# First full version of the fused layer: tanh recurrence, output projection and norms, then a sorted top-2 mixture of experts, in hand-synchronised Bass

A Trainium2 kernel in raw Bass, reviewed for correctness before it was run.

## The reference

~~~python
import numpy as np
import jax
import jax.numpy as jnp
def _softmax(x, axis=-1):
    return jax.nn.softmax(x, axis=axis)
def _gelu(x):
    return jax.nn.gelu(x, approximate=True)
def _silu(x):
    return jax.nn.silu(x)
def _sigmoid(x):
    return jax.nn.sigmoid(x)
def _layernorm(x, axis=-1, eps=1e-05):
    m = jnp.mean(x, axis=axis, keepdims=True)
    v = jnp.var(x, axis=axis, keepdims=True)
    return (x - m) / jnp.sqrt(v + eps)
def _scatter_add(tgt, idx, src, axis=0):
    return tgt.at[idx].add(src)
def _segment_sum(src, seg, n):
    return jax.ops.segment_sum(src, seg, n)
kernel_name = 'mk_sandwich_d1_jaxref_r8_8ca1ba'
def setup_inputs(seed: int=0):
    np.random.seed(seed)
    _w = jnp.asarray
    def _L0_attn_setup():
        import jax, jax.numpy as jnp
        import numpy as np
        key = jax.random.key(seed)
        k1, k2, k3, k4 = jax.random.split(key, 4)
        B, S, D_in, D_state, D_out = (8, 256, 128, 128, 128)
        x = jax.random.normal(k1, (B, S, D_in), dtype=jnp.float32)
        A = jax.random.uniform(k2, (D_state,), dtype=jnp.float32) * 0.1
        B_w = jax.random.uniform(k3, (D_state, D_in), dtype=jnp.float32, minval=-0.01, maxval=0.01)
        bound = 1.0 / np.sqrt(D_state)
        kw, kb = jax.random.split(k4)
        Wo = jax.random.uniform(kw, (D_out, D_state), dtype=jnp.float32, minval=-bound, maxval=bound)
        bo = jax.random.uniform(kb, (D_out,), dtype=jnp.float32, minval=-bound, maxval=bound)
        return {'x': x, 'A': A, 'B_w': B_w, 'Wo': Wo, 'bo': bo}
    _L0_attn_in = _L0_attn_setup()
    def _L0_ffn_setup():
        import jax, jax.numpy as jnp
        import numpy as np
        B, S, H = (2, 256, 128)
        E, I, K = (8, 512, 2)
        def _moe_forward(x, gate_w, wg, wu, wd):
            b, s, h = x.shape
            x_flat = x.reshape(-1, h)
            logits = x_flat @ gate_w.T
            top_v, top_i = jax.lax.top_k(logits, K)
            probs = jax.nn.softmax(top_v.astype(jnp.float32), axis=-1).astype(logits.dtype)
            one_hot = jax.nn.one_hot(top_i, E, dtype=probs.dtype)
            combine = jnp.einsum('tk,tke->et', probs, one_hot)
            def body(acc, ws):
                wge, wue, wde, we = ws
                hidden = jax.nn.silu(x_flat @ wge.T) * (x_flat @ wue.T)
                return (acc + we[:, None] * (hidden @ wde.T), None)
            out, _ = jax.lax.scan(body, jnp.zeros_like(x_flat), (wg, wu, wd, combine))
            return out.reshape(b, s, h)
        key = jax.random.key(seed)
        ks = jax.random.split(key, 5)
        scale_h = 1.0 / np.sqrt(H)
        scale_i = 1.0 / np.sqrt(I)
        x = jax.random.normal(ks[0], (B, S, H), dtype=jnp.float32)
        gate_w = jax.random.normal(ks[1], (E, H), dtype=jnp.float32) * scale_h
        wg = jax.random.normal(ks[2], (E, I, H), dtype=jnp.float32) * scale_h
        wu = jax.random.normal(ks[3], (E, I, H), dtype=jnp.float32) * scale_h
        wd = jax.random.normal(ks[4], (E, H, I), dtype=jnp.float32) * scale_i
        return {'x': x, 'gate_w': gate_w, 'wg': wg, 'wu': wu, 'wd': wd}
    _L0_ffn_in = _L0_ffn_setup()
    _d = {'L0_attn_x': _L0_attn_in['x'], 'L0_attn_A': _L0_attn_in['A'], 'L0_attn_B_w': _L0_attn_in['B_w'], 'L0_attn_Wo': _L0_attn_in['Wo'], 'L0_attn_bo': _L0_attn_in['bo'], 'L0_ffn_gate_w': _L0_ffn_in['gate_w'], 'L0_ffn_wg': _L0_ffn_in['wg'], 'L0_ffn_wu': _L0_ffn_in['wu'], 'L0_ffn_wd': _L0_ffn_in['wd']}
    _x0 = _d['L0_attn_x']
    _d['L0_attn_x'] = jax.random.normal(jax.random.fold_in(jax.random.key(seed), 1), (32, 256, 128), dtype=_x0.dtype)
    del _x0
    return _d
def reference(L0_attn_x, L0_attn_A, L0_attn_B_w, L0_attn_Wo, L0_attn_bo, L0_ffn_gate_w, L0_ffn_wg, L0_ffn_wu, L0_ffn_wd):
    def _L0_attn_ref(x, A, B_w, Wo, bo):
        import jax, jax.numpy as jnp
        import numpy as np
        Bsz = x.shape[0]
        D_state = A.shape[0]
        exp_decay = jnp.exp(-jnp.minimum(A, 10.0))
        Bx = jnp.einsum('bsi,ni->bsn', x, B_w)
        def step(state, bx_t):
            state = jnp.tanh(exp_decay * state + bx_t)
            return (state, state)
        init = jnp.zeros((Bsz, D_state), dtype=x.dtype)
        _, h = jax.lax.scan(step, init, jnp.swapaxes(Bx, 0, 1))
        h = jnp.swapaxes(h, 0, 1)
        out = jnp.einsum('bsn,on->bso', h, Wo) + bo
        return out
    def _L0_ffn_ref(x, gate_w, wg, wu, wd):
        import jax, jax.numpy as jnp
        import numpy as np
        B, S, H = (2, 256, 128)
        E, I, K = (8, 512, 2)
        def _moe_forward(x, gate_w, wg, wu, wd):
            b, s, h = x.shape
            x_flat = x.reshape(-1, h)
            logits = x_flat @ gate_w.T
            top_v, top_i = jax.lax.top_k(logits, K)
            probs = jax.nn.softmax(top_v.astype(jnp.float32), axis=-1).astype(logits.dtype)
            one_hot = jax.nn.one_hot(top_i, E, dtype=probs.dtype)
            combine = jnp.einsum('tk,tke->et', probs, one_hot)
            def body(acc, ws):
                wge, wue, wde, we = ws
                hidden = jax.nn.silu(x_flat @ wge.T) * (x_flat @ wue.T)
                return (acc + we[:, None] * (hidden @ wde.T), None)
            out, _ = jax.lax.scan(body, jnp.zeros_like(x_flat), (wg, wu, wd, combine))
            return out.reshape(b, s, h)
        return _moe_forward(x, gate_w, wg, wu, wd)
    x = L0_attn_x
    x = x + _layernorm(_L0_attn_ref(_layernorm(x, axis=-1), L0_attn_A, L0_attn_B_w, L0_attn_Wo, L0_attn_bo), axis=-1)
    x = x + _layernorm(_L0_ffn_ref(_layernorm(x, axis=-1), L0_ffn_gate_w, L0_ffn_wg, L0_ffn_wu, L0_ffn_wd), axis=-1)
    return x
_drawn_inputs = setup_inputs
def setup_inputs(seed=0):
    import zlib
    import numpy as np
    out = dict(_drawn_inputs(seed))
    spreads = {}
    factors = {}
    for name, (base, spread) in spreads.items():
        noise = np.random.default_rng([zlib.crc32(name.encode()), seed]).standard_normal(out[name].shape)
        drawn = base * np.exp(spread * noise) if base else spread * noise
        out[name] = jnp.asarray(drawn.astype(out[name].dtype))
    for name, factor in factors.items():
        out[name] = (out[name] * factor).astype(out[name].dtype)
    return out
~~~

## The kernel

A first version; none has passed the check yet.

The kernel keeps the 8192 tokens resident in SBUF, normalises and projects them, and runs the 256-step tanh recurrence in place. It then applies the output projection, both norms and the gate. Each token is scattered twice into a DRAM buffer sorted by expert. 136 tiles of 128 rows then run through the expert weights, using a high and low float32r split to keep precision. The two results per token are gathered back, mixed with the top-2 softmax, normalised and added to the residual. All ordering is by explicit semaphores, with double-buffered tiles indexed by `u`.

~~~python
from contextlib import ExitStack
import concourse.bass as bass
from concourse import mybir
F32 = mybir.dt.float32
F32R = mybir.dt.float32r
BF16 = mybir.dt.bfloat16
I32 = mybir.dt.int32
U32 = mybir.dt.uint32
ALU = mybir.AluOpType
ACT = mybir.ActivationFunctionType
AX = mybir.AxisListType
P = 128
EPS = 1e-5
def wait_for(eng, sem, value):
    if isinstance(value, int) and value <= 0:
        return
    eng.wait_ge(sem, value)
def wait_apart(eng, settled, sem, value):
    if not isinstance(value, int):
        value = eng.snap(value)
    eng.wait_ge(settled, 1)
    eng.wait_ge(sem, value)
def in_pairs(eng, lo, hi, step):
    if lo == 0:
        step(0, 0)
        step(1, 1)
        lo = 2
    if lo < hi:
        with eng.Fori(lo // 2, hi // 2) as i:
            step(2 * i, 0)
            step(2 * i + 1, 1)
def build(nc, x, A, B_w, Wo, bo, gate_w, wg, wu, wd, out):
    NB, S, D = x.shape
    E, I, _ = wg.shape
    TPT = P // NB
    NT = S // TPT
    GT = 4
    NG = NT // GT
    NCH = 4
    GPC = NG // NCH
    IC = I // P
    NTOK = NT * P
    CAP = NTOK + P
    MT = 2 * NTOK // P + E
    SPARE = E * CAP
    ROWS = SPARE + E * P
    assert D == P and NB * TPT == P and NG % 2 == 0 and MT % 2 == 0 and I == GT * P
    x_sorted = nc.dram_tensor("x_sorted", [ROWS, D], F32, kind="Internal").ap()
    y_sorted = nc.dram_tensor("y_sorted", [ROWS, D], F32, kind="Internal").ap()
    ctx = ExitStack()
    with ctx:
        def sb(name, shape, dt=F32):
            return ctx.enter_context(nc.sbuf_tensor(name, shape, dt))
        def sem(name):
            return ctx.enter_context(nc.semaphore(name))
        ps = ctx.enter_context(nc.psum_tensor("ps", [P, 8, 512], F32))
        X = sb("X", [P, NT, D])
        H = sb("H", [P, NT, P])
        wg_hi, wg_lo = sb("wg_hi", [P, E * I], F32R), sb("wg_lo", [P, E * I], F32R)
        wu_hi, wu_lo = sb("wu_hi", [P, E * I], F32R), sb("wu_lo", [P, E * I], F32R)
        wd_hi, wd_lo = sb("wd_hi", [P, E * I], F32R), sb("wd_lo", [P, E * I], F32R)
        ident = sb("ident", [P, P])
        below = sb("below", [P, P], BF16)
        ones_bf = sb("ones_bf", [P, P], BF16)
        ones_f = sb("ones_f", [P, P])
        below_f = sb("below_f", [E, E])
        half = sb("half", [P, GT])
        expert_id = sb("expert_id", [P, GT, E])
        expert_row = sb("expert_row", [P, GT, E])
        tile_no = sb("tile_no", [E, MT])
        ecol = sb("ecol", [E, 2])
        tail_row = sb("tail_row", [P, E])
        decay = sb("decay", [P, 1])
        a_col = sb("a_col", [P, 1])
        bo_row = sb("bo_row", [1, D])
        BwT, WoT = sb("BwT", [P, P]), sb("WoT", [P, P])
        gateT = sb("gateT", [P, E])
        small_w = sb("small_w", [P, 2, P])
        gate_in = sb("gate_in", [E, P])
        wstage = sb("wstage", [P, 2, 512])
        xT = sb("xT", [P, 2, 512])
        tmp = sb("tmp", [P, 2, 512])
        xh2 = sb("xh2", [P, 2, 512])
        hid = sb("hid", [P, 2, 512])
        hT_hi, hT_lo = sb("hT_hi", [P, 2, 512], F32R), sb("hT_lo", [P, 2, 512], F32R)
        xeT_hi, xeT_lo = sb("xeT_hi", [P, 2, P], F32R), sb("xeT_lo", [P, 2, P], F32R)
        y_out = sb("y_out", [P, 2, D])
        u_step = ps[:, 7, :]
        st = sb("st", [P, 2, GT, 6])
        mv = sb("mv", [P, 2, GT, 2])
        ve = sb("ve", [P, 2, GT])
        rs = sb("rs", [P, 2, GT])
        nmr = sb("nmr", [P, 2, GT])
        st2 = sb("st2", [P, 2, GT, 6])
        mv2 = sb("mv2", [P, 2, GT, 2])
        ve2 = sb("ve2", [P, 2, GT])
        rs2 = sb("rs2", [P, 2, GT])
        lg = sb("lg", [P, 2, GT, E])
        mx = sb("mx", [P, 2, GT, 8])
        mi = sb("mi", [P, 2, GT, 8], U32)
        oh = sb("oh", [P, 2, 2, GT, E])
        mem = sb("mem", [P, 2, GT, E], BF16)
        gsum = sb("gsum", [P, 2, E])
        msum = sb("msum", [P, 2, E], BF16)
        rank = sb("rank", [P, 2, GT, E])
        sel = sb("sel", [P, 2, 2, GT, E])
        pos = sb("pos", [P, 2, NT], I32)
        pos_w = sb("pos_w", [P, 2, 2, GT], I32)
        margin = sb("margin", [P, NT])
        th = sb("th", [P, NT])
        prob = sb("prob", [P, 2, NT])
        tail = sb("tail", [P, E], I32)
        cnt = sb("cnt", [E, 8])
        cnt_i = sb("cnt_i", [E, 2], I32)
        tb = sb("tb", [E, 4, MT])
        tiles = sb("tiles", [1, 2, MT], I32)
        zero = sb("zero", [P, D])
        x_in = [sem(f"x_in{c}") for c in range(NCH)]
        small_in, w_in0, w_in1 = sem("small_in"), sem("w_in0"), sem("w_in1")
        w_in = (w_in0, w_in1)
        pool_k, const_ok = sem("pool_k"), sem("const_ok")
        prep_t, prep_c = sem("prep_t"), sem("prep_c")
        w_t, w_hi_ok, w_lo_ok = sem("w_t"), sem("w_hi_ok"), sem("w_lo_ok")
        ln1_st, ln1_mv, ln1_ve, ln1_rs, ln1_x = (sem("ln1_" + n) for n in ("st", "mv", "ve", "rs", "x"))
        ln1_t, ln1_xT, bx_mm, bx_ok = sem("ln1_t"), sem("ln1_xT"), sem("bx_mm"), sem("bx_ok")
        u_ok, h_ok = sem("u_ok"), sem("h_ok")
        hs_ok, o_mm, o_st, o_mv, o_ve, o_rs, o_nm, o_n, x1_ok = (
            sem("o_" + n) for n in ("hs", "mm", "st", "mv", "ve", "rs", "nm", "n", "x1"))
        l2_st, l2_mv, l2_ve, l2_rs, l2_x, l2_t, l2_xT = (
            sem("l2_" + n) for n in ("st", "mv", "ve", "rs", "x", "t", "xT"))
        lg_mm, lg_ok, mx_ok, mi_ok, oh_ok, mem_ok, gs_ok, ms_ok = (
            sem(n) for n in ("lg_mm", "lg_ok", "mx_ok", "mi_ok", "oh_ok", "mem_ok", "gs_ok", "ms_ok"))
        rk_mm, rk_ok, sel_ok, pos_ok = (sem(n) for n in ("rk_mm", "rk_ok", "sel_ok", "pos_ok"))
        pos_kept, pos_back = sem("pos_kept"), sem("pos_back")
        scat = [sem("scat0"), sem("scat1")]
        fill_ok = sem("fill_ok")
        c_mm, c_ok, t_ok = sem("c_mm"), sem("c_ok"), sem("t_ok")
        tiles_mm, tiles_ok, tail_ok, tailed = sem("tiles_mm"), sem("tiles_ok"), sem("tail_ok"), sem("tailed")
        xe_in = [sem("xe_in0"), sem("xe_in1")]
        xe_t, xe_hi, xe_lo = sem("xe_t"), sem("xe_hi"), sem("xe_lo")
        gu_mm, silu_ok, hid_ok, hT_t, hT_hi_ok, hT_lo_ok = (
            sem(n) for n in ("gu_mm", "silu_ok", "hid_ok", "hT_t", "hT_hi_ok", "hT_lo_ok"))
        y_mm, y_ok = sem("y_mm"), sem("y_ok")
        y_st = [sem("y_st0"), sem("y_st1")]
        th_ok, pr_ok = sem("th_ok"), sem("pr_ok")
        gath = [sem("gath0"), sem("gath1")]
        f_a, f_b, f_st, f_mv, f_ve, f_rs, f_n, f_ok = (
            sem("f_" + n) for n in ("a", "b", "st", "mv", "ve", "rs", "n", "ok"))
        out_ok = [sem("out_ok0"), sem("out_ok1")]
        NW = 3 * E
        def tiles4(buf, u):
            return buf[:, u, :].rearrange("p (k d) -> p k d", k=GT)
        block = ctx.enter_context(nc.Block())
        @block.sync
        def _(sp):
            for c in range(NCH):
                for s in range(TPT):
                    sp.dma_start(X[s * NB:(s + 1) * NB, c * (NT // NCH):(c + 1) * (NT // NCH), :],
                                 x[:, c * (S // NCH) + s:(c + 1) * (S // NCH):TPT, :]).then_inc(x_in[c], 16)
                if c == 0:
                    sp.dma_start(small_w[:, 0, :], B_w).then_inc(small_in, 16)
                    sp.dma_start(small_w[:, 1, :], Wo).then_inc(small_in, 16)
                    sp.dma_start(gate_in[:], gate_w).then_inc(small_in, 16)
                    sp.dma_start(bo_row[:], bo.rearrange("(a d) -> a d", a=1)).then_inc(small_in, 16)
                    sp.dma_start(a_col[:], A.rearrange("(d a) -> d a", a=1)).then_inc(small_in, 16)
            for which, w in enumerate((wg, wu, wd)):
                def load(e, u, which=which, w=w):
                    n = which * E + e
                    wait_for(sp, w_t, n - 1)
                    if which < 2:
                        src = w[bass.ds(e, 1), :, :].rearrange("a (k p) d -> p (a k) d", p=P)
                    else:
                        src = w[bass.ds(e, 1), :, :].rearrange("a d (k i) -> d (a k) i", i=P)
                    sp.dma_start(tiles4(wstage, u), src).then_inc(w_in[u], 16)
                if which == 0:
                    load(0, 0)
                    load(1, 1)
                with sp.Fori(1 if which == 0 else 0, E // 2) as i:
                    load(2 * i, 0)
                    load(2 * i + 1, 1)
            sp.wait_ge(tiles_ok, 1)
            sp.wait_ge(tailed, 16 * E)
            sp.wait_ge(fill_ok, 16 * E)
            for u in range(2):
                sp.wait_ge(scat[u], 16 * 2 * GT * NG // 2)
            def rows_of(n):
                return sp.value_load(tiles[0:1, 0, bass.ds(n, 1)], min_val=0, max_val=ROWS - P)
            def load_rows(n, u):
                wait_for(sp, xe_t, n - 1)
                sp.dma_start(wstage[:, u, 0:D], x_sorted[bass.ds(rows_of(n), P), :]).then_inc(xe_in[u], 16)
            def store_rows(n, u):
                sp.wait_ge(y_ok, n + 1)
                sp.dma_start(y_sorted[bass.ds(rows_of(n), P), :], y_out[:, u, :]).then_inc(y_st[u], 16)
            load_rows(0, 0)
            load_rows(1, 1)
            with sp.Fori(1, MT // 2) as i:
                for u in range(2):
                    load_rows(2 * i + u, u)
                    store_rows(2 * i + u - 2, u)
            store_rows(MT - 2, 0)
            store_rows(MT - 1, 1)
            def store_out(g, u):
                sp.wait_ge(f_ok, g + 1)
                for s in range(TPT):
                    dst = out.rearrange("b (g t s) d -> g s b t d", t=GT, s=TPT)
                    sp.dma_start(dst[bass.ds(g, 1), s].rearrange("a b t d -> (a b) t d"),
                                 tiles4(tmp, u)[s * NB:(s + 1) * NB]).then_inc(out_ok[u], 16)
            in_pairs(sp, 0, NG, store_out)
            for u in range(2):
                sp.wait_ge(out_ok[u], 16 * TPT * NG // 2)
        @block.gpsimd
        def _(pool):
            pool.memset(ident[:], 0.0).then_inc(pool_k, 1)
            pool.memset(below[:], 0.0).then_inc(pool_k, 1)
            pool.memset(below_f[:], 0.0).then_inc(pool_k, 1)
            pool.memset(ones_bf[:], 1.0).then_inc(const_ok, 1)
            pool.memset(ones_f[:], 1.0).then_inc(const_ok, 1)
            pool.memset(half[:], -0.5).then_inc(const_ok, 1)
            pool.memset(zero[:], 0.0).then_inc(const_ok, 1)
            pool.memset(msum[:], 0.0).then_inc(const_ok, 1)
            pool.wait_ge(pool_k, 3)
            pool.affine_select(out=ident[:], in_=ident[:], compare_op=ALU.not_equal, fill=1.0, base=0,
                               pattern=[[-1, P]], channel_multiplier=1).then_inc(const_ok, 1)
            pool.affine_select(out=below[:], in_=below[:], compare_op=ALU.is_ge, fill=1.0, base=0,
                               pattern=[[-1, P]], channel_multiplier=1).then_inc(const_ok, 1)
            pool.affine_select(out=below_f[:], in_=below_f[:], compare_op=ALU.is_ge, fill=1.0, base=0,
                               pattern=[[-1, E]], channel_multiplier=1).then_inc(const_ok, 1)
            iota = dict(allow_small_or_imprecise_dtypes=True)
            pool.iota(expert_id[:], [[0, GT], [1, E]], base=0, channel_multiplier=0, **iota).then_inc(const_ok, 1)
            pool.iota(expert_row[:], [[0, GT], [CAP, E]], base=0, channel_multiplier=0, **iota).then_inc(const_ok, 1)
            pool.iota(tile_no[:], [[1, MT]], base=0, channel_multiplier=0, **iota).then_inc(const_ok, 1)
            pool.iota(ecol[:, 0:1], [[0, 1]], base=0, channel_multiplier=1, **iota).then_inc(const_ok, 1)
            pool.iota(ecol[:, 1:2], [[0, 1]], base=0, channel_multiplier=CAP, **iota).then_inc(const_ok, 1)
            pool.iota(tail_row[:], [[CAP, E]], base=0, channel_multiplier=1, **iota).then_inc(const_ok, 1)
            pool.wait_ge(const_ok, 14)
            for k in range(E):
                pool.dma_start(x_sorted[SPARE + k * P:SPARE + (k + 1) * P, :], zero[:]).then_inc(fill_ok, 16)
            def power(ve_, rs_, ready, done):
                def step(g, u):
                    pool.wait_ge(ready, g + 1)
                    pool.tensor_tensor(rs_[:, u, :], ve_[:, u, :], half[:], ALU.pow).then_inc(done, 1)
                return step
            in_pairs(pool, 0, NG, power(ve, rs, ln1_ve, ln1_rs))
            def route(g, u):
                pool.wait_ge(o_ve, g + 1)
                pool.tensor_tensor(rs[:, u, :], ve[:, u, :], half[:], ALU.pow).then_inc(o_rs, 1)
                pool.wait_ge(o_n, GT * g + GT)
                pool.tensor_tensor(X[:, bass.ds(GT * g, GT), :], X[:, bass.ds(GT * g, GT), :],
                                   tiles4(tmp, u), ALU.add).then_inc(x1_ok, 1)
                pool.wait_ge(l2_ve, g + 1)
                pool.tensor_tensor(rs2[:, u, :], ve2[:, u, :], half[:], ALU.pow).then_inc(l2_rs, 1)
                pool.wait_ge(pos_ok, g + 1)
                pool.tensor_copy(pos[:, :, bass.ds(GT * g, GT)], pos_w[:, u, :, :]).then_inc(pos_kept, 1)
                for k in range(GT):
                    for c in range(2):
                        pool.indirect_dma_start(
                            out=x_sorted, out_offset=bass.IndirectOffsetOnAxis(
                                ap=pos_w[:, u, c, k:k + 1], axis=0),
                            in_=xh2[:, u, k * P:(k + 1) * P], in_offset=None,
                            bounds_check=ROWS - 1, oob_is_err=False).then_inc(scat[u], 16)
            in_pairs(pool, 0, NG, route)
            pool.wait_ge(tail_ok, 1)
            for e in range(E):
                pool.indirect_dma_start(
                    out=x_sorted, out_offset=bass.IndirectOffsetOnAxis(ap=tail[:, e:e + 1], axis=0),
                    in_=zero[:], in_offset=None, bounds_check=ROWS - 1, oob_is_err=False).then_inc(tailed, 16)
            for u in range(2):
                pool.wait_ge(y_st[u], 16 * MT // 2)
                pool.wait_ge(scat[u], 16 * 2 * GT * NG // 2)
            pool.wait_ge(pos_kept, NG)
            def gather(g, u):
                wait_for(pool, f_b, GT * (g - 1))
                if not isinstance(g, int):
                    pool.wait_ge(gath[u], 8 * 2 * GT * (g - u))
                pool.tensor_copy(pos_w[:, u, :, :], pos[:, :, bass.ds(GT * g, GT)]).then_inc(pos_back, 1)
                wait_apart(pool, const_ok, pos_back, g + 1)
                for k in range(GT):
                    for c, buf in enumerate((xh2, hid)):
                        pool.indirect_dma_start(
                            out=buf[:, u, k * P:(k + 1) * P], out_offset=None, in_=y_sorted,
                            in_offset=bass.IndirectOffsetOnAxis(
                                ap=pos_w[:, u, c, k:k + 1], axis=0),
                            bounds_check=ROWS - 1, oob_is_err=False).then_inc(gath[u], 16)
                pool.wait_ge(f_ve, g + 1)
                pool.tensor_tensor(rs[:, u, :], ve[:, u, :], half[:], ALU.pow).then_inc(f_rs, 1)
            in_pairs(pool, 0, NG, gather)
        @block.tensor
        def _(pe):
            pe.wait_ge(const_ok, 14)
            pe.wait_ge(small_in, 16 * 5)
            pe.transpose(ps[:, 0, 0:P], small_w[:, 0, :], ident[:])
            pe.transpose(ps[:, 0, P:2 * P], small_w[:, 1, :], ident[:])
            pe.transpose(ps[:, 0, 2 * P:2 * P + E], gate_in[:], ident[0:E, 0:E]).then_inc(prep_t, 1)
            pe.wait_ge(prep_c, 4)
            def bx_group(g, u):
                pe.wait_ge(ln1_x, GT * g + GT)
                wait_for(pe, ln1_xT, g - 1)
                for k in range(GT):
                    last = pe.transpose(ps[:, u, k * P:(k + 1) * P], xT[:, u, k * P:(k + 1) * P], ident[:])
                last.then_inc(ln1_t, 1)
                pe.wait_ge(ln1_xT, g + 1)
                wait_for(pe, bx_ok, g - 1)
                pe.matmul(ps[:, 2 + u, :], BwT[:], tmp[:, u, :], start=True, stop=True).then_inc(bx_mm, 1)
            in_pairs(pe, 0, NG, bx_group)
            def weight(n, u, i):
                pe.wait_ge(w_in[u], 16 * i + 16)
                wait_for(pe, w_lo_ok, n - 1)
                for k in range(IC):
                    last = pe.transpose(ps[:, 4 + u, k * P:(k + 1) * P], wstage[:, u, k * P:(k + 1) * P], ident[:])
                last.then_inc(w_t, 1)
            weight(0, 0, 0)
            weight(1, 1, 0)
            with pe.Fori(1, NW // 2) as i:
                weight(2 * i, 0, i)
                weight(2 * i + 1, 1, i)
            def attend(g, u):
                pe.wait_ge(hs_ok, g + 1)
                wait_for(pe, o_n, GT * (g - 1))
                pe.matmul(tiles4(ps, 4 + u), ones_f[0:1, :],
                          bo_row[:].rearrange("a (k d) -> a k d", k=1).broadcast_to([1, GT, D]),
                          start=True, stop=False)
                for k in range(GT):
                    last = pe.matmul(ps[:, 4 + u, k * P:(k + 1) * P], hid[:, u, k * P:(k + 1) * P], WoT[:],
                                     start=False, stop=k == GT - 1)
                last.then_inc(o_mm, 1)
                pe.wait_ge(l2_x, GT * g + GT)
                wait_for(pe, l2_xT, g - 1)
                for k in range(GT):
                    last = pe.transpose(ps[:, u, k * P:(k + 1) * P], xh2[:, u, k * P:(k + 1) * P], ident[:])
                last.then_inc(l2_t, 1)
                pe.wait_ge(l2_xT, g + 1)
                wait_for(pe, lg_ok, g - 1)
                for k in range(GT):
                    last = pe.matmul(ps[:, 2 + u, k * E:(k + 1) * E], xT[:, u, k * P:(k + 1) * P], gateT[:],
                                     start=True, stop=True)
                last.then_inc(lg_mm, 1)
                pe.wait_ge(mem_ok, g + 1)
                wait_for(pe, ms_ok, g)
                wait_for(pe, rk_ok, g - 1)
                rk = ps[:, 6 + u, 0:GT * E].rearrange("p (k e) -> p k e", k=GT)
                pe.matmul(rk, below[:], mem[:, u, :, :], start=True, stop=False)
                pe.matmul(rk, ones_bf[:], msum[:, (1 - u):(2 - u), :].broadcast_to([P, GT, E]),
                          start=False, stop=False)
                for k in range(GT - 1):
                    last = pe.matmul(rk[:, k + 1:GT, :], ones_bf[:],
                                     mem[:, u, k:k + 1, :].broadcast_to([P, GT - 1 - k, E]),
                                     start=False, stop=k == GT - 2)
                last.then_inc(rk_mm, 1)
            in_pairs(pe, 0, NG, attend)
            pe.wait_ge(ms_ok, NG)
            pe.wait_ge(rk_ok, NG)
            pe.matmul(ps[0:E, 0, 0:1], msum[:, 1, :], ones_bf[:, 0:1], start=True, stop=True)
            pe.matmul(ps[:, 0, E:2 * E], ones_bf[:], msum[:, 1, :], start=True, stop=True).then_inc(c_mm, 1)
            pe.wait_ge(c_ok, 1)
            pe.matmul(ps[0:E, 1, 0:1], below_f[:], cnt[:, 1:2], start=True, stop=True)
            pe.matmul(ps[0:E, 1, 1:2], ones_f[0:E, 0:E], cnt[:, 1:2], start=True, stop=True).then_inc(c_mm, 1)
            pe.wait_ge(t_ok, 1)
            pe.matmul(ps[0:1, 2, 0:MT], ones_f[0:E, 0:1], tb[:, 2, :], start=True, stop=True)
            pe.matmul(ps[0:1, 3, 0:MT], ones_f[0:E, 0:1], tb[:, 3, :], start=True, stop=True).then_inc(tiles_mm, 1)
            pe.wait_ge(tiles_ok, 1)
            pe.wait_ge(w_lo_ok, NW)
            pe.wait_ge(w_hi_ok, NW)
            def t_x(n, u, i):
                pe.wait_ge(xe_in[u], 16 * i + 16)
                wait_for(pe, xe_hi, n)
                wait_for(pe, xe_lo, n)
                pe.transpose(ps[:, 6, 0:P], wstage[:, u, 0:P], ident[:]).then_inc(xe_t, 1)
            def gate_up(n, u):
                pe.wait_ge(xe_hi, n + 1)
                pe.wait_ge(xe_lo, n + 1)
                wait_for(pe, hid_ok, n - 1)
                e = pe.value_load(tiles[0:1, 1, bass.ds(n, 1)], min_val=0, max_val=E - 1)
                for b, hi, lo in ((0, wg_hi, wg_lo), (2, wu_hi, wu_lo)):
                    acc = ps[:, b + u, :]
                    pe.matmul(acc, xeT_hi[:, u, :], hi[:, bass.ds(e * I, I)], start=True, stop=False)
                    pe.matmul(acc, xeT_hi[:, u, :], lo[:, bass.ds(e * I, I)], start=False, stop=False)
                    last = pe.matmul(acc, xeT_lo[:, u, :], hi[:, bass.ds(e * I, I)], start=False, stop=True)
                last.then_inc(gu_mm, 1)
            def t_h(n, u):
                pe.wait_ge(hid_ok, n + 1)
                wait_for(pe, hT_hi_ok, n - 1)
                wait_for(pe, hT_lo_ok, n - 1)
                for k in range(IC):
                    last = pe.transpose(ps[:, 4 + u, k * P:(k + 1) * P], hid[:, u, k * P:(k + 1) * P], ident[:])
                last.then_inc(hT_t, 1)
            def down(n, u):
                pe.wait_ge(hT_hi_ok, n + 1)
                pe.wait_ge(hT_lo_ok, n + 1)
                wait_for(pe, y_ok, n)
                e = pe.value_load(tiles[0:1, 1, bass.ds(n, 1)], min_val=0, max_val=E - 1)
                for k in range(IC):
                    h, l = hT_hi[:, u, k * P:(k + 1) * P], hT_lo[:, u, k * P:(k + 1) * P]
                    pe.matmul(ps[:, 7, 0:D], h, wd_hi[:, bass.ds(e * I + k * P, P)], start=k == 0, stop=False)
                    pe.matmul(ps[:, 7, 0:D], h, wd_lo[:, bass.ds(e * I + k * P, P)], start=False, stop=False)
                    last = pe.matmul(ps[:, 7, 0:D], l, wd_hi[:, bass.ds(e * I + k * P, P)],
                                     start=False, stop=k == IC - 1)
                last.then_inc(y_mm, 1)
            t_x(0, 0, 0)
            gate_up(0, 0)
            t_x(1, 1, 0)
            gate_up(1, 1)
            t_h(0, 0)
            with pe.Fori(1, MT // 2) as i:
                for u in range(2):
                    n = 2 * i + u
                    t_x(n, u, i)
                    gate_up(n, u)
                    t_h(n - 1, 1 - u)
                    down(n - 2, u)
            t_h(MT - 1, 1)
            down(MT - 2, 0)
            down(MT - 1, 1)
        @block.scalar
        def _(act):
            act.wait_ge(prep_c, 4)
            act.activation(decay[:], a_col[:], ACT.Exp, scale=-1.0).then_inc(prep_c, 1)
            def bx_group(g, u):
                act.wait_ge(ln1_t, g + 1)
                wait_for(act, bx_mm, g - 1)
                act.copy(tmp[:, u, :], ps[:, u, :]).then_inc(ln1_xT, 1)
                act.wait_ge(bx_mm, g + 1)
                act.copy(H[:, bass.ds(GT * g, GT), :], tiles4(ps, 2 + u)).then_inc(bx_ok, 1)
            in_pairs(act, 0, NG, bx_group)
            for which, (hi) in enumerate((wg_hi, wu_hi, wd_hi)):
                def high(e, u, which=which, hi=hi):
                    act.wait_ge(w_t, which * E + e + 1)
                    act.copy(hi[:, bass.ds(e * I, I)], ps[:, 4 + u, :]).then_inc(w_hi_ok, 1)
                with act.Fori(0, E // 2) as i:
                    high(2 * i, 0)
                    high(2 * i + 1, 1)
            with act.Fori(0, S // 2) as i:
                for u in range(2):
                    act.wait_ge(u_ok, 2 * i + u + 1)
                    act.activation(H[:].rearrange("p t c -> p (t c)")[:, bass.ds((2 * i + u) * NB, NB)],
                                   ps[:, 6 + u, 0:NB], ACT.Tanh).then_inc(h_ok, 1)
            def attend(g, u):
                act.wait_ge(h_ok, TPT * GT * g + TPT * GT)
                wait_for(act, o_mm, g - 1)
                act.copy(tiles4(hid, u), H[:, bass.ds(GT * g, GT), :]).then_inc(hs_ok, 1)
                act.wait_ge(o_nm, g + 1)
                wait_for(act, x1_ok, g - 1)
                for k in range(GT):
                    act.activation(tmp[:, u, k * P:(k + 1) * P], ps[:, 4 + u, k * P:(k + 1) * P], ACT.Identity,
                                   bias=nmr[:, u, k:k + 1], scale=rs[:, u, k:k + 1]).then_inc(o_n, 1)
                act.wait_ge(l2_t, g + 1)
                wait_for(act, lg_mm, g - 1)
                act.copy(xT[:, u, :], ps[:, u, :]).then_inc(l2_xT, 1)
            in_pairs(act, 0, NG, attend)
            act.wait_ge(lg_ok, NG)
            act.wait_ge(mx_ok, GT * NG + NG)
            act.activation(th[:], margin[:], ACT.Tanh, scale=0.5).then_inc(th_ok, 1)
            def xe_high(n, u):
                act.wait_ge(xe_t, n + 1)
                wait_for(act, gu_mm, n - 1)
                act.copy(xeT_hi[:, u, :], ps[:, 6, 0:P]).then_inc(xe_hi, 1)
            def silu(n, u):
                act.wait_ge(gu_mm, n + 1)
                wait_for(act, hid_ok, n - 1)
                act.activation(tmp[:, u, :], ps[:, u, :], ACT.Silu).then_inc(silu_ok, 1)
            def hT_high(n, u):
                act.wait_ge(hT_t, n + 1)
                wait_for(act, y_mm, n - 1)
                act.copy(hT_hi[:, u, :], ps[:, 4 + u, :]).then_inc(hT_hi_ok, 1)
            xe_high(0, 0)
            silu(0, 0)
            xe_high(1, 1)
            silu(1, 1)
            hT_high(0, 0)
            with act.Fori(1, MT // 2) as i:
                for u in range(2):
                    n = 2 * i + u
                    xe_high(n, u)
                    silu(n, u)
                    hT_high(n - 1, 1 - u)
            hT_high(MT - 1, 1)
        @block.vector
        def _(dve):
            dve.wait_ge(small_in, 16 * 5)
            dve.tensor_scalar(a_col[:], a_col[:], 10.0, None, ALU.min).then_inc(prep_c, 1)
            dve.wait_ge(prep_t, 1)
            dve.tensor_copy(BwT[:], ps[:, 0, 0:P]).then_inc(prep_c, 1)
            dve.tensor_copy(WoT[:], ps[:, 0, P:2 * P]).then_inc(prep_c, 1)
            dve.tensor_copy(gateT[:], ps[:, 0, 2 * P:2 * P + E]).then_inc(prep_c, 1)
            def stats(src, g, st_, mv_, ve_, u, s_st, s_mv, s_ve):
                for k in range(GT):
                    dve.bn_stats(st_[:, u, k, :], src(k)).then_inc(s_st, 1)
                wait_apart(dve, const_ok, s_st, GT * g + GT)
                for k in range(GT):
                    dve.bn_aggr(mv_[:, u, k, :], st_[:, u, k, :]).then_inc(s_mv, 1)
                dve.wait_ge(s_mv, GT * g + GT)
                dve.tensor_scalar(ve_[:, u, :], mv_[:, u, :, 1], EPS, None, ALU.add).then_inc(s_ve, 1)
            def ln1(g, u):
                wait_for(dve, ln1_rs, g - 1)
                stats(lambda k: X[:, bass.ds(GT * g + k, 1), :], g, st, mv, ve, u, ln1_st, ln1_mv, ln1_ve)
                dve.wait_ge(ln1_rs, g + 1)
                wait_for(dve, ln1_t, g - 1)
                for k in range(GT):
                    dve.tensor_scalar(xT[:, u, k * P:(k + 1) * P], X[:, bass.ds(GT * g + k, 1), :],
                                      mv[:, u, k, 0:1], rs[:, u, k:k + 1],
                                      ALU.subtract, ALU.mult).then_inc(ln1_x, 1)
            for c in range(NCH):
                dve.wait_ge(x_in[c], 16 * TPT)
                in_pairs(dve, c * GPC, (c + 1) * GPC, ln1)
            for which, (hi, lo) in enumerate(((wg_hi, wg_lo), (wu_hi, wu_lo), (wd_hi, wd_lo))):
                def low(e, u, which=which, hi=hi, lo=lo):
                    dve.wait_ge(w_hi_ok, which * E + e + 1)
                    dve.tensor_tensor(lo[:, bass.ds(e * I, I)], ps[:, 4 + u, :],
                                      hi[:, bass.ds(e * I, I)].bitcast(F32), ALU.subtract).then_inc(w_lo_ok, 1)
                with dve.Fori(0, E // 2) as i:
                    low(2 * i, 0)
                    low(2 * i + 1, 1)
            Hf = H[:].rearrange("p t c -> p (t c)")
            dve.wait_ge(prep_c, 5)
            dve.wait_ge(bx_ok, NG)
            dve.tensor_copy(ps[:, 6, 0:NB], Hf[:, 0:NB]).then_inc(u_ok, 1)
            def linear(t, u):
                dve.wait_ge(h_ok, t)
                dve.scalar_tensor_tensor(out=ps[:, 6 + u, 0:NB], in0=Hf[:, bass.ds((t - 1) * NB, NB)],
                                         scalar=decay[:, 0:1], in1=Hf[:, bass.ds(t * NB, NB)],
                                         op0=ALU.mult, op1=ALU.add).then_inc(u_ok, 1)
            linear(1, 1)
            with dve.Fori(1, S // 2) as i:
                linear(2 * i, 0)
                linear(2 * i + 1, 1)
            def attend(g, u):
                dve.wait_ge(o_mm, g + 1)
                stats(lambda k: ps[:, 4 + u, k * P:(k + 1) * P], g, st, mv, ve, u, o_st, o_mv, o_ve)
                dve.wait_ge(o_rs, g + 1)
                dve.scalar_tensor_tensor(out=nmr[:, u, :], in0=mv[:, u, :, 0], scalar=-1.0, in1=rs[:, u, :],
                                         op0=ALU.mult, op1=ALU.mult).then_inc(o_nm, 1)
                dve.wait_ge(x1_ok, g + 1)
                stats(lambda k: X[:, bass.ds(GT * g + k, 1), :], g, st2, mv2, ve2, u, l2_st, l2_mv, l2_ve)
                dve.wait_ge(l2_rs, g + 1)
                if not isinstance(g, int):
                    dve.wait_ge(scat[u], 8 * 2 * GT * (g - u))
                for k in range(GT):
                    dve.tensor_scalar(xh2[:, u, k * P:(k + 1) * P], X[:, bass.ds(GT * g + k, 1), :],
                                      mv2[:, u, k, 0:1], rs2[:, u, k:k + 1],
                                      ALU.subtract, ALU.mult).then_inc(l2_x, 1)
                dve.wait_ge(lg_mm, g + 1)
                dve.tensor_copy(lg[:, u, :, :], ps[:, 2 + u, 0:GT * E].rearrange("p (k e) -> p k e", k=GT)
                                ).then_inc(lg_ok, 1)
                wait_apart(dve, const_ok, lg_ok, g + 1)
                for k in range(GT):
                    dve.max(out=mx[:, u, k, :], in_=lg[:, u, k, :]).then_inc(mx_ok, 1)
                wait_apart(dve, const_ok, mx_ok, (GT + 1) * g + GT)
                for k in range(GT):
                    dve.max_index(mi[:, u, k, :], mx[:, u, k, :], lg[:, u, k, :]).then_inc(mi_ok, 1)
                dve.tensor_tensor(margin[:, bass.ds(GT * g, GT)], mx[:, u, :, 0], mx[:, u, :, 1],
                                  ALU.subtract).then_inc(mx_ok, 1)
                dve.wait_ge(mi_ok, GT * g + GT)
                for c in range(2):
                    dve.tensor_tensor(oh[:, u, c, :, :], expert_id[:],
                                      mi[:, u, :, c:c + 1].broadcast_to([P, GT, E]),
                                      ALU.is_equal).then_inc(oh_ok, 1)
                dve.wait_ge(oh_ok, 2 * g + 2)
                dve.tensor_tensor(mem[:, u, :, :], oh[:, u, 0, :, :], oh[:, u, 1, :, :], ALU.add).then_inc(mem_ok, 1)
                dve.wait_ge(mem_ok, g + 1)
                dve.tensor_reduce(gsum[:, u, :], mem[:, u, :, :].rearrange("p k e -> p e k"), AX.X,
                                  ALU.add).then_inc(gs_ok, 1)
                dve.wait_ge(gs_ok, g + 1)
                wait_for(dve, ms_ok, g)
                wait_for(dve, rk_mm, g)
                dve.tensor_tensor(msum[:, u, :], gsum[:, u, :], msum[:, 1 - u, :], ALU.add).then_inc(ms_ok, 1)
                dve.wait_ge(rk_mm, g + 1)
                dve.tensor_tensor(rank[:, u, :, :], ps[:, 6 + u, 0:GT * E].rearrange("p (k e) -> p k e", k=GT),
                                  expert_row[:], ALU.add).then_inc(rk_ok, 1)
                dve.wait_ge(rk_ok, g + 1)
                for c in range(2):
                    dve.tensor_tensor(sel[:, u, c, :, :], oh[:, u, c, :, :], rank[:, u, :, :],
                                      ALU.mult).then_inc(sel_ok, 1)
                dve.wait_ge(sel_ok, 2 * g + 2)
                wait_for(dve, pos_kept, g - 1)
                with nc.allow_low_precision(reason="whole numbers below 2^24"):
                    dve.tensor_reduce(pos_w[:, u, :, :], sel[:, u, :, :, :], AX.X, ALU.add).then_inc(pos_ok, 1)
            dve.wait_ge(const_ok, 14)
            in_pairs(dve, 0, NG, attend)
            dve.wait_ge(c_mm, 1)
            cs = sem("cs")
            dve.tensor_scalar(cnt_i[:, 0:1], ps[0:E, 0, 0:1], float(P - 1), None, ALU.add).then_inc(cs, 1)
            dve.tensor_tensor(tail[:], ps[:, 0, E:2 * E], tail_row[:], ALU.add).then_inc(tail_ok, 1)
            dve.wait_ge(cs, 1)
            dve.tensor_single_scalar(cnt_i[:, 1:2], cnt_i[:, 0:1], 7, ALU.arith_shift_right).then_inc(cs, 1)
            dve.wait_ge(cs, 2)
            dve.tensor_copy(cnt[:, 1:2], cnt_i[:, 1:2]).then_inc(c_ok, 1)
            dve.wait_ge(c_ok, 1)
            dve.wait_ge(c_mm, 2)
            dve.tensor_copy(cnt[:, 2:3], ps[0:E, 1, 0:1]).then_inc(cs, 1)
            dve.tensor_tensor(cnt[:, 3:4], ps[0:E, 1, 0:1], cnt[:, 1:2], ALU.add).then_inc(cs, 1)
            dve.tensor_copy(cnt[:, 6:7], ps[0:E, 1, 1:2]).then_inc(cs, 1)
            dve.wait_ge(cs, 5)
            dve.scalar_tensor_tensor(out=cnt[:, 4:5], in0=cnt[:, 2:3], scalar=-float(P), in1=ecol[:, 1:2],
                                     op0=ALU.mult, op1=ALU.add).then_inc(cs, 1)
            dve.tensor_scalar(cnt[:, 5:6], cnt[:, 6:7], -float(P), float(SPARE), ALU.mult, ALU.add
                              ).then_inc(cs, 1)
            dve.tensor_scalar(tb[:, 0, :], tile_no[:], cnt[:, 2:3], None, ALU.is_ge).then_inc(cs, 1)
            dve.wait_ge(cs, 8)
            dve.scalar_tensor_tensor(out=tb[:, 1, :], in0=tile_no[:], scalar=cnt[:, 3:4], in1=tb[:, 0, :],
                                     op0=ALU.is_lt, op1=ALU.mult).then_inc(cs, 1)
            dve.tensor_scalar(tb[:, 2, :], tile_no[:], float(P), cnt[:, 4:5], ALU.mult, ALU.add).then_inc(cs, 1)
            dve.wait_ge(cs, 10)
            dve.tensor_tensor(tb[:, 2, :], tb[:, 2, :], tb[:, 1, :], ALU.mult).then_inc(cs, 1)
            dve.tensor_scalar(tb[:, 3, :], tb[:, 1, :], ecol[:, 0:1], None, ALU.mult).then_inc(cs, 1)
            dve.tensor_scalar(tb[0:1, 0, :], tile_no[0:1, :], cnt[0:1, 6:7], None, ALU.is_ge).then_inc(cs, 1)
            dve.wait_ge(cs, 13)
            dve.tensor_scalar(tb[0:1, 1, :], tile_no[0:1, :], float(P), cnt[0:1, 5:6], ALU.mult,
                              ALU.add).then_inc(cs, 1)
            dve.wait_ge(cs, 14)
            dve.tensor_tensor(tb[0:1, 1, :], tb[0:1, 1, :], tb[0:1, 0, :], ALU.mult).then_inc(cs, 1)
            dve.wait_ge(cs, 15)
            dve.tensor_tensor(tb[0:1, 2, :], tb[0:1, 2, :], tb[0:1, 1, :], ALU.add).then_inc(t_ok, 1)
            dve.wait_ge(tiles_mm, 1)
            dve.tensor_copy(tiles[:, 0, :], ps[0:1, 2, 0:MT]).then_inc(cs, 1)
            dve.wait_ge(cs, 16)
            dve.tensor_copy(tiles[:, 1, :], ps[0:1, 3, 0:MT]).then_inc(tiles_ok, 1)
            dve.wait_ge(th_ok, 1)
            dve.tensor_scalar(prob[:, 0, :], th[:], 0.5, 0.5, ALU.mult, ALU.add).then_inc(pr_ok, 1)
            dve.tensor_scalar(prob[:, 1, :], th[:], -0.5, 0.5, ALU.mult, ALU.add).then_inc(pr_ok, 1)
            def xe_low(n, u):
                dve.wait_ge(xe_hi, n + 1)
                wait_for(dve, gu_mm, n - 1)
                dve.tensor_tensor(xeT_lo[:, u, :], ps[:, 6, 0:P], xeT_hi[:, u, :].bitcast(F32),
                                  ALU.subtract).then_inc(xe_lo, 1)
            def hidden(n, u):
                dve.wait_ge(silu_ok, n + 1)
                wait_for(dve, hT_t, n - 1)
                dve.tensor_tensor(hid[:, u, :], tmp[:, u, :], ps[:, 2 + u, :], ALU.mult).then_inc(hid_ok, 1)
            def hT_low(n, u):
                dve.wait_ge(hT_hi_ok, n + 1)
                wait_for(dve, y_mm, n - 1)
                dve.tensor_tensor(hT_lo[:, u, :], ps[:, 4 + u, :], hT_hi[:, u, :].bitcast(F32),
                                  ALU.subtract).then_inc(hT_lo_ok, 1)
            def y_copy(n, u, i):
                dve.wait_ge(y_mm, n + 1)
                wait_for(dve, y_st[u], 16 * i)
                dve.tensor_copy(y_out[:, u, :], ps[:, 7, 0:D]).then_inc(y_ok, 1)
            xe_low(0, 0)
            hidden(0, 0)
            xe_low(1, 1)
            hidden(1, 1)
            hT_low(0, 0)
            with dve.Fori(1, MT // 2) as i:
                for u in range(2):
                    n = 2 * i + u
                    xe_low(n, u)
                    hidden(n, u)
                    hT_low(n - 1, 1 - u)
                    y_copy(n - 2, u, i - 1)
            hT_low(MT - 1, 1)
            y_copy(MT - 2, 0, MT // 2 - 1)
            y_copy(MT - 1, 1, MT // 2 - 1)
            dve.wait_ge(pr_ok, 2)
            def finish(g, u):
                if isinstance(g, int):
                    dve.wait_ge(gath[u], 16 * 2 * GT)
                else:
                    dve.wait_ge(gath[u], 8 * 2 * GT * (g - u) + 16 * 2 * GT)
                    dve.wait_ge(out_ok[u], 8 * TPT * (g - u))
                for k in range(GT):
                    c = slice(k * P, (k + 1) * P)
                    dve.tensor_scalar(tmp[:, u, c], xh2[:, u, c], prob[:, 0, bass.ds(GT * g + k, 1)], None,
                                      ALU.mult).then_inc(f_a, 1)
                dve.wait_ge(f_a, GT * g + GT)
                for k in range(GT):
                    c = slice(k * P, (k + 1) * P)
                    dve.scalar_tensor_tensor(out=tmp[:, u, c], in0=hid[:, u, c],
                                             scalar=prob[:, 1, bass.ds(GT * g + k, 1)], in1=tmp[:, u, c],
                                             op0=ALU.mult, op1=ALU.add).then_inc(f_b, 1)
                dve.wait_ge(f_b, GT * g + GT)
                stats(lambda k: tmp[:, u, k * P:(k + 1) * P], g, st, mv, ve, u, f_st, f_mv, f_ve)
                dve.wait_ge(f_rs, g + 1)
                for k in range(GT):
                    c = slice(k * P, (k + 1) * P)
                    dve.tensor_scalar(tmp[:, u, c], tmp[:, u, c], mv[:, u, k, 0:1], rs[:, u, k:k + 1],
                                      ALU.subtract, ALU.mult).then_inc(f_n, 1)
                dve.wait_ge(f_n, GT * g + GT)
                dve.tensor_tensor(tiles4(tmp, u), tiles4(tmp, u), X[:, bass.ds(GT * g, GT), :],
                                  ALU.add).then_inc(f_ok, 1)
            in_pairs(dve, 0, NG, finish)
_INS = ['L0_attn_x', 'L0_attn_A', 'L0_attn_B_w', 'L0_attn_Wo', 'L0_attn_bo', 'L0_ffn_gate_w',
        'L0_ffn_wg', 'L0_ffn_wu', 'L0_ffn_wd']
def kernel(**inputs):
    import numpy as _np
    import concourse.bacc as _bacc
    from concourse import mybir as _mybir
    from concourse.bass_utils import run_bass_kernel_spmd as _run
    nc = _bacc.Bacc("TRN2", target_bir_lowering=False, num_devices=1)
    arrays, args = {}, []
    for name in _INS:
        a = _np.ascontiguousarray(inputs[name])
        arrays[f"in_{name}_dram"] = a
        args.append(nc.dram_tensor(f"in_{name}_dram", a.shape, _mybir.dt.from_np(a.dtype),
                                   kind="ExternalInput").ap())
    shape = inputs['L0_attn_x'].shape
    args.append(nc.dram_tensor("out_0_dram", shape, _mybir.dt.float32, kind="ExternalOutput").ap())
    build(nc, *args)
    r = _run(nc, [arrays], core_ids=[0])
    return r.results[0]["out_0_dram"]
~~~

## The check

The check is the build for the chip, then a run in the instruction-level simulator with its race detector on. The run must end, and the outputs must be finite and agree with the reference within bounds. The ways it can end:

A. it passes
B. a data race: two accesses to the same memory (SBUF, PSUM or DRAM) that nothing orders, a PSUM bank conflict among them
C. a semaphore race: a wait that different increments can meet, or an increment or clear that is not ordered with a wait and can change what the wait sees
D. deadlock or hang: instructions wait on each other for ever, whether the build finds the cycle, the simulator stops, or the run times out
E. NaN or inf turns up in an output or on the way
F. wrong values: finite, but they differ from the reference by more than the check allows
G. a read of memory that was never written or still holds another tile's data, or an access out of bounds
H. the build refuses the kernel: no space, an operand or instruction that the hardware rules do not allow, or a check of the builder such as low-precision accumulation
I. the chip stops the program with an error

## The review, before the run

Sizes: NB=32, TPT=4, NT=64, NG=16, MT=136, CAP=8320, SPARE=66560, ROWS=67584.

**Space.** `X` and `H` take 64 KiB per partition and the six weight tensors 96 KiB. The rest is about 45 KiB, so the total is near 204.6 KiB. The Trainium skill's SBUF page gives about 208 KiB usable, so it fits narrowly. About 95 semaphores are used.

**Recurrence.** `H` column `time*NB+b` matches the load, where partition is `s*32+b` and time is `4t+s`. `linear(t)` waits `h_ok >= t`, which covers both the read of column t-1 and reuse of bank 6+u. ACT waits `u_ok >= t+1` before overwriting column t. Safe.

**Weights.** Load n waits `w_t >= n-1`, and PE reuses bank 4+u after `w_lo_ok >= n-1`. DVE reads the bank only after ACT's `w_hi_ok`. Transposed layouts match the later slices. `attend(0)` reaches bank 4 through `hs_ok`, which follows the whole scan and hence every `low`.

**Attend.**
- Bank 4+u is reused after `o_n >= 4(g-1)`.
- The bias matmul starts the whole bank and four more accumulate onto set bits.
- The gate's four `start=True` matmuls share a bank but accumulate nothing across regions.
- `mx_ok` rises 5 per group, matching `(GT+1)*g+GT` and ACT's final 80.
- `msum[u]` is rewritten only after `rk_mm >= g`, when its PE reader is done. Its counts are at most 64, exact in bf16.
- `xh2[u]` and `pos_w[u]` wait on `scat[u] >= 64(g-u)`, which is 128 per earlier group of that parity. No later scatter can be in flight at that wait.

**Sorting.** Ranks are exclusive through `below`, earlier tiles and `msum`. Per-expert rows stay below 8192, and the 128 tail rows fit in CAP. At least 128 tiles are real, so the last spare row is at most 66560+7*128=67456, the `max_val` used. The `cs` counts 1, 2, 5, 8, 10, 13, 14, 15, 16 match the increments. In-place overwrites of `tb` row 0 come after their readers. SP waits for all scatters, tails and fills, so no unwritten row of `x_sorted` is read.

**Expert loop.**
- Bank 6 is freed by `xe_hi` and `xe_lo >= n`, banks u and 2+u by `hid_ok >= n-1`.
- Banks 4+u are freed by both `hT_*_ok >= n-1`, and bank 7 by `y_ok >= n`.
- PE trip n needs only load n; SP issues load n+1 after store n-2, which PE trip n produces. No cycle.
- `y_copy` waits `16*i` stores; the last trips use 67. Pool waits 1088, which is 68 stores per parity.

**Finish.** Gather g waits `f_b >= 4(g-1)` and the previous `gath[u]`. DVE waits `64(g-u)+128`. `out_ok[u]` rises 64 per group and is awaited as `32(g-u)`, then 512 at the end. Same-engine reads after writes (`f_a`, `f_b`, `f_n`, `s_st`, `s_mv`) all have waits.

**Semaphore races.** Each DMA semaphore is awaited only at the total of all issued transfers. `prep_c` mixes DVE and ACT, but ACT's increment follows the value 4.

**Numerics.** Norms use variance plus EPS to the power -0.5, on GpSimd and SBUF only. `0.5±0.5*tanh(margin/2)` is the two-way softmax. Routing logits are fp32. The three-term split keeps the expert matmuls accurate. A top-2 flip from rounding is possible but rare.

**Least trust.** Acceptance by the builder deserves least trust:
- the register-addressed scalar `prob[:, 0, bass.ds(GT * g + k, 1)]` in `finish`;
- the [P,1,128] inputs from `X[:, bass.ds(GT * g + k, 1), :]` against [P,128] outputs;
- `"a b t d -> (a b) t d"`, which merges a unit dimension whose stride does not match.

Element counts agree in each, and nothing shown forbids them. A second doubt is whether unordered scatters to disjoint rows of `x_sorted` are judged by real addresses. The rows are distinct.

Chances: A 56%, B 9%, C 4%, D 5%, E 2%, F 6%, G 3%, H 13%, I 2%.

Forecast: A

## The result

The version passed the check.

## Why

The version passed as shown. No earlier try and no run with a part left out is shown, so the reasons below come from the code, and every slip named is not run.

**Recurrence.** `linear` waits `dve.wait_ge(h_ok, t)`, so tanh t-1 has finished before column t-1 is read. ACT waits `u_ok` at `2 * i + u + 1` before it replaces column t. A wait on `t - 1` would let DVE read a column that still holds the projected input.

The step at t=255 leaves ACT reading bank 7, which the rank matmuls of odd groups later write. DVE's last `linear` proves only tanh 254 finished. The last tanh is ordered by ACT's program order ahead of `hs_ok`. The Trainium skill's TensorE page calls ACT strict FIFO.

**Selection counts.** Each group adds four maxima and one margin to `mx_ok`. `(GT + 1) * g + GT` is therefore 4 at g=0 and 9 at g=1. Had it been `GT * g + GT`, the wait at g=1 would be 8. That is met after three of the four maxima, and `max_index` could read an unfinished row.

**Buffers read by scatters.** `dve.wait_ge(scat[u], 8 * 2 * GT * (g - u))` asks for 128 per earlier group of that parity, exactly what eight transfers of 16 give. It protects both `xh2[u]` and `pos_w[u]`. Without it, DVE could rewrite rows that a DMA is still reading.

**Sorted rows.** An expert has at most 8192 rows, and its zero tail ends at or before row 8319 of its 8320. Scatters, tails and spare fills therefore touch different rows. SP waits for all three before the first `load_rows`. Without the tails, a partial tile would read rows of `x_sorted` that nothing wrote.

**Expert loop.** Bank 7 is shared by every tile. `wait_for(pe, y_ok, n)` in `down` holds until `y_copy(n-1)` is done. The other wait on DVE there, `hT_lo_ok`, is met by `hT_low(n)`, which stands before `y_copy(n-1)` in DVE's order. Inside the loop the `y_ok` wait is doubled all the same: `gate_up(n+2)`, ahead of `down(n)` in PE's order, waits for `xe_low(n+2)`, which stands after `y_copy(n-1)`. After the loop no such `gate_up` stands ahead of the last two `down` calls, and there, with `n - 1`, PE could overwrite the bank during the copy.

Some other waits are doubled. The `xe_lo` wait in `t_x` is already implied by the preceding `gate_up`. The `f_b` wait in `gather` is implied by the previous group's `f_ve` wait.

PE's trip n needs load n only, and SP places load n+1 after store n-2, so the two do not block each other.

**Output.** `tmp[u]` is rewritten after `out_ok[u]` reaches `8 * TPT * (g - u)`, which is 64 per earlier group of that parity.

**Numbers.** Per-partition counts in `msum` stay at or below 64, exact in bf16. Gate logits use fp32 operands. Of the four products of high and low parts, the kernel leaves out the product of the two low parts; the low parts are themselves stored as float32r.

**Builder.** The pass shows that the register-addressed scalars and the unit-dimension shapes were accepted.

**Not settled.** The result gives no error margin. It does not say how close any token came to a changed top-2 choice, or how the detector compares rows addressed by indices.

## On a chip

The ScalarE page describes Exp, Tanh and Silu on the chip as table approximations with error budgets, and nothing shown says how the simulator computes them, so the error through 256 recurrent steps is open on silicon. Nothing shown compares the simulator's float32r rounding with the chip's either. The orderings rest on the semaphores in the code and, as for bank 7's last tanh, on an engine's program order, and a run on a chip is not shown.

## The review in hindsight

The forecast was right. The deciding steps were the expert loop, where "PE trip n needs only load n" closed the cycle question, and the real-number counts for `scat`, `mx_ok`, `out_ok` and the spare rows.

The 13% for a refusal went to three named spots, such as `prob[:, 0, bass.ds(GT * g + k, 1)]`. The build accepted all of them.

Two small flaws remain. The line "`y_copy` waits `16*i` stores" confuses a semaphore value with a count: the wait is for i stores of 16 each. The review also closed bank 4 after the scan but not banks 6 and 7, which the rank matmuls reuse. Bank 6 follows from DVE's wait on `h_ok` at t=255 and the later `mem_ok`. Bank 7's last tanh read needs ACT's order before `hs_ok`. Tracing both would have closed the handover with lines of code.

## What to carry to other kernels

In a hand-synchronised kernel, write down for each semaphore what one trip adds, then check each wait at the second and third trip. A semaphore shared by two kinds of instruction needs the combined count, as `mx_ok` does here. For a bank or buffer shared by all trips, find the last reader of the previous trip and check whether what the writer's other waits are met by, those of its earlier calls included, stands before or after that reader in its engine's order. Keep at most one awaited batch in flight per DMA semaphore, because the skill's DMA page says only the full count shows that all data has landed.
